# A change to a kernel

A Trainium2 kernel in raw Bass. Each change is traced through the code before it is run; then its result is given, and at the end why.

## The inputs

From the reference program:

~~~python
kernel_name = 'mk_adj_resnorm_d4_adj_r2_64a9f6'
~~~

The reference program's inputs, by name, type and shape:

~~~text
x: float32 [64, 128, 128]
adj: int32 [64, 128, 128]
nodemask: float32 [64, 128]
L0_gnn_W_fwd: float32 [128, 128]
L0_gnn_W_bwd: float32 [128, 128]
L0_gnn_W_loop: float32 [128, 128]
L0_gnn_Wg_fwd: float32 [128, 128]
L0_gnn_Wg_bwd: float32 [128, 128]
L0_gnn_Wg_loop: float32 [128, 128]
L0_gnn_b_fwd: float32 [39, 128]
L0_gnn_b_bwd: float32 [39, 128]
L0_gnn_b_loop: float32 [1, 128]
L0_gnn_bg_fwd: float32 [39, 128]
L0_gnn_bg_bwd: float32 [39, 128]
L0_gnn_bg_loop: float32 [1, 128]
L1_gnn_W: float32 [128, 128]
L1_gnn_a_1: float32 [128, 1]
L1_gnn_a_2: float32 [128, 1]
L1_gnn_a_12: float32 [128, 128]
L1_gnn_W_1: float32 [128, 128]
L1_gnn_W_2: float32 [128, 128]
L2_gnn_Wq: float32 [128, 128]
L2_gnn_bq: float32 [128]
L2_gnn_Wk: float32 [128, 128]
L2_gnn_bk: float32 [128]
L2_gnn_Wv: float32 [128, 128]
L2_gnn_bv: float32 [128]
L2_gnn_Wo: float32 [128, 128]
L2_gnn_bo: float32 [128]
L3_gnn_W: float32 [128, 128]
L3_gnn_a: float32 [32]
~~~

## The kernel

This version passes the check below. Parts that the changes do not touch are left out, as marked.

~~~python
from contextlib import ExitStack
import concourse.bass as bass
from concourse import mybir
F32 = mybir.dt.float32
BF16 = mybir.dt.bfloat16
I32 = mybir.dt.int32
ALU = mybir.AluOpType
ACT = mybir.ActivationFunctionType
AX = mybir.AxisListType
GRAPHS, N, D = 64, 128, 128
G = 4
BATCHES = GRAPHS // G
W = G * D
HEADS = 8
HD = D // HEADS
HP = 32
HQ = 4
UNITS = G * HEADS // HQ
ALPHA = 0.2
EPS = 1e-5
MASKED = -1e30
REL_LAST = 40
RELS = REL_LAST - 1
def need(eng, sem, value):
    if not isinstance(value, int) or value > 0:
        eng.wait_ge(sem, value)
def need_or(eng, sem, value, before, count):
    if isinstance(value, int) and value <= 0:
        eng.wait_ge(before, count)
    else:
        eng.wait_ge(sem, value)
def real(b):
    return not isinstance(b, int) or 0 <= b < BATCHES
def every_batch(eng, body, before=False, after=0):
    for b in range(-1 if before else 0, 4):
        body(b, b % 2, b // 2)
    with eng.Fori(2, BATCHES // 2 - 1) as turn:
        body(2 * turn, 0, turn)
        body(2 * turn + 1, 1, turn)
    for b in range(BATCHES - 2, BATCHES + after):
        body(b, b % 2, b // 2)
def later_layers(eng, layer1, layer2, layer3, last):
    every_batch(eng, layer1, after=1)
    layer2(-1, 1, -1)
    layer1(BATCHES + 1, 1, BATCHES // 2)
    every_batch(eng, layer2)
    for u in range(UNITS):
        layer2(BATCHES, 0, BATCHES // 2, (u,))
        layer3(-1, 1, -1, (u,))
    every_batch(eng, layer3, after=last)
def build(nc, t, out, layers=4):
    ctx = ExitStack()
    with ctx:
        def sb(name, shape, dt=F32):
            return ctx.enter_context(nc.sbuf_tensor(name, shape, dt))
        sems = {}
        def sem(name):
            if name not in sems:
                sems[name] = ctx.enter_context(nc.semaphore(name))
            return sems[name]
        bank = [ctx.enter_context(nc.psum_tensor(f"bank{i}", [128, 512], F32)) for i in range(8)]
        def cols(i, n=D):
            return slice(i * n, i * n + n)
# ... lines 64 to 69 left out
        NAT = ["L0_gnn_W_loop", "L0_gnn_Wg_loop", "L1_gnn_W", "L1_gnn_a_12", "L2_gnn_Wq", "L2_gnn_Wk",
# ... lines 71 to 102 left out
        X = sb("X", [128, GRAPHS * D])
# ... lines 104 to 134 left out
        P = [sb(f"P{i}", [128, HQ * N]) for i in range(4)]
# ... lines 136 to 141 left out
        oT = [sb(f"oT{i}", [128, 2 * N]) for i in range(2)]
        eT = [sb(f"eT{s}", [128, W], BF16) for s in range(2)]
        er = sb("er", [128, G * 2 * HEADS])
        ep = sb("ep", [128, G * 128], BF16)
        block = ctx.enter_context(nc.Block())
        def v3(ap, a):
            return ap.rearrange("p (a c) -> p a c", a=a)
        def over(ap, shape):
            return ap.broadcast_to(shape)
        def x_of(b):
            return X[:, bass.ts(b, W)]
        def adj_of(b):
            return adj[:, bass.ts(b, W)]
        def heads_of(mask, b, g):
            return mask[:, bass.ts(G * b + g, N)].unsqueeze(1).broadcast_to([128, HQ, N])
        prep = []
        def add(dst, lhsT, rhs=None, after=-1):
            prep.append((dst, lhsT, rhs, after))
            return len(prep) - 1
# ... lines 161 to 177 left out
        def prep_dve(dve, steps):
            for i in steps:
                dst = prep[i][0]
                dve.wait_ge(sem("prep_mm"), i + 1)
                nc.vector.tensor_copy(dst, bank[4 + i % 4][:, 0:dst.shape[-1]]).then_inc(sem("prep"), 1)
# ... lines 183 to 201 left out
        STEPS = GRAPHS * (RELS + 1)
        def if_general(eng, body):
            eng.wait_ge(sem("flag_set"), 1)
            value = eng.value_load(flag[0:1, 0:1], min_val=0, max_val=1)
            with eng.If(value > 0):
                eng.wait_ge(sem("L0_norm_done"), BATCHES)
                body(eng)
                eng.wait_ge(sem("G_kept"), 16 * GRAPHS)
        def general_steps(eng, step, bias=None):
            step(0, 0, True, 0)
            with eng.Fori(1, GRAPHS) as g:
                step(g, g, True, 0)
            with eng.Fori(0, RELS) as r:
                if bias:
                    bias(r)
                with eng.Fori(0, GRAPHS) as g:
                    step(GRAPHS * (r + 1) + g, g, False, r)
        def general_sync(sp):
            def body(sp):
                def bias(r):
                    sp.wait_ge(sem("G_hg"), GRAPHS * (r + 1))
                    for i, n in enumerate(("b_fwd", "bg_fwd", "b_bwd", "bg_bwd")):
                        src = t[f"L0_gnn_{n}"][bass.ds(r, 1), :].rearrange("a d -> (a d)").partition_broadcast(128)
                        sp.dma_start(gbias[:, cols(i)], src).then_inc(sem("G_bias"), 16)
                def load(i, g, loop, r):
                    need(sp, sem("G_sum"), i)
                    sp.dma_start(gx, t["x"][bass.ds(g, 1)].rearrange("g n d -> (g n) d")).then_inc(sem("G_x"), 16)
                    sp.dma_start(ga, t["adj"][bass.ds(g, 1)].rearrange("g n d -> (g n) d")).then_inc(sem("G_adj"), 16)
                general_steps(sp, load, bias)
                def again(g):
                    sp.wait_ge(sem("G_sum"), STEPS)
                    need(sp, sem("G_y"), g)
                    sp.dma_start(gx, t["x"][bass.ds(g, 1)].rearrange("g n d -> (g n) d")).then_inc(sem("G_x"), 16)
                    sp.wait_ge(sem("G_norm"), g + 1)
                    sp.dma_start(X[:, bass.ts(g, D)], xn[0][:, 0:D]).then_inc(sem("G_kept"), 16)
# ... lines 237 to 251 left out
                def bias(r):
                    dve.wait_ge(sem("G_onehot"), GRAPHS * (r + 1))
                    dve.wait_ge(sem("G_bias"), 64 * (r + 1))
                    nc.vector.tensor_scalar(rel[:], rel[:], 1.0, None, ALU.add).then_inc(sem("G_rel"), 1)
# ... lines 256 to 298 left out
        def general_act(act):
            def body(act):
                def step(i, g, loop, r):
                    act.wait_ge(sem("G_hg"), i + 1)
                    gate = v3(ghg, 4)[:, 1:(2 if loop else 4):2, :]
                    nc.scalar.activation(gate, gate, ACT.Sigmoid).then_inc(sem("G_gate"), 1)
                general_steps(act, step)
            if_general(act, body)
# ... lines 307 to 331 left out
            def body(pool):
                def norm(g):
                    need(pool, sem("G_kept"), 16 * g)
                    pool.wait_ge(sem("G_stats"), g + 1)
                    nc.gpsimd.tensor_tensor(gln[:, 2:3], gln[:, 1:2], neghalf[:, 0:1], ALU.pow)
                    pool.drain()
                    nc.gpsimd.tensor_scalar(xn[0][:, 0:D], yb[0][:, 0:D], gln[:, 0:1], gln[:, 2:3], ALU.add, ALU.mult)\
                      .then_inc(sem("G_norm"), 1)
                norm(0)
                with pool.Fori(1, GRAPHS) as g:
                    norm(g)
            if_general(pool, body)
        @block.sync
        def _(sp):
            def load(b, s, turn):
                need(sp, sem(f"adj_loaded{s}"), 16 * turn)
                need(sp, sem(f"x_loaded{s}"), 16 * turn)
                sp.dma_start(v3(x_of(b), G), t["x"][bass.ts(b, G)].rearrange("g n d -> n g d"))\
                  .then_inc(sem(f"x_loaded{s}"), 16)
                sp.dma_start(v3(adj_of(b), G), t["adj"][bass.ts(b, G)].rearrange("g n m -> n g m"))\
                  .then_inc(sem(f"adj_loaded{s}"), 16)
            def stage0(b, s, turn):
                sp.wait_ge(sem(f"x_loaded{s}"), 16 * (turn + 1))
                need(sp, sem("L0_xT_mm"), b - 1)
                sp.dma_start(xs[s][:], x_of(b)).then_inc(sem(f"L0_staged{s}"), 16)
            def layer0(b, s, turn):
                if real(b + 2):
                    load(b + 2, s, turn + 1)
                if real(b + 1):
                    stage0(b + 1, 1 - s, turn + s)
                if real(b - 4):
                    keep(0, b - 4, s, turn - 2)
            def keep(L, b, s, turn):
                sp.wait_ge(sem(f"L{L}_norm_done"), b + 1)
                if L < layers - 1:
                    sp.dma_start(x_of(b), xn[s][:]).then_inc(sem(f"L{L}_kept{s}"), 16)
                else:
                    sp.dma_start(out[bass.ts(b, G)].rearrange("g n d -> n g d"), v3(xn[s][:], G))\
                      .then_inc(sem(f"L{L}_kept{s}"), 16)
            def layer(L, lag):
                def both(b, s, turn):
                    if real(b) and (L == 1 or not isinstance(b, int) or b >= 2):
                        stage(L)(b, s, turn)
                    if isinstance(b, int) and BATCHES <= b < BATCHES + 2 and L < 3:
                        stage(L + 1)(b - BATCHES, s, 0)
                    if real(b - lag):
                        keep(L, b - lag, (s + lag) % 2, turn)
                every_batch(sp, both, after=lag)
            def stage(L):
                def load(b, s, turn):
                    if isinstance(b, int) and b < 2:
                        sp.wait_ge(sem(f"L{L - 1}_xT_mm"), BATCHES - 1 + b)
                        free = None
                    else:
                        free = sp.snap(b - 1)
                        sp.wait_ge(sem(f"L{L}_xT_mm"), free)
                    sp.wait_ge(sem(f"L{L - 1}_kept{s}"), 16 * (turn + 1))
                    sp.dma_start(xs[s][:], x_of(b)).then_inc(sem(f"L{L}_staged{s}"), 16)
                return load
            load(0, 0, 0)
            every_batch(sp, layer0, before=True, after=4)
            general_sync(sp)
            for L in (1, 2, 3):
                layer(L, lag=4)
            for s in range(2):
                sp.wait_ge(sem(f"L{layers - 1}_kept{s}"), 16 * BATCHES // 2)
        def norm_pow(pool, L, b, s, turn):
            if isinstance(b, int) and b < 2:
                if L > 0:
                    pool.wait_ge(sem(f"L{L - 1}_kept{s}"), 16 * BATCHES // 2)
            else:
                pool.wait_ge(sem(f"L{L}_kept{s}"), 16 * turn)
            pool.wait_ge(sem(f"L{L}_stats_done"), b + 1)
            nc.gpsimd.tensor_tensor(ln[s][:, 2 * G:3 * G], ln[s][:, G:2 * G], neghalf[:], ALU.pow)
            pool.drain()
        def norm_scale(L, s, graphs):
            for g in graphs:
                last = nc.gpsimd.tensor_scalar(xn[s][:, cols(g)], yb[s][:, cols(g)], ln[s][:, g:g + 1],
                                               ln[s][:, 2 * G + g:2 * G + g + 1], ALU.add, ALU.mult)
            if g == G - 1:
                last.then_inc(sem(f"L{L}_norm_done"), 1)
        def norm_pool(pool, L, b, s, turn):
            norm_pow(pool, L, b, s, turn)
            norm_scale(L, s, range(G))
        def y_slot_free(dve, L, b):
            if isinstance(b, int) and b < 2:
                if L > 0:
                    dve.wait_ge(sem(f"L{L - 1}_norm_done"), BATCHES - 1 + b)
            else:
                dve.wait_ge(sem(f"L{L}_norm_done"), b - 1)
        def stats_nodes(dve, L, b, s, graphs):
            dve.wait_ge(sem(f"L{L}_y_done"), b + 1)
            for g in graphs:
                nc.vector.bn_stats(bn[s][:, cols(g, 6)], yb[s][:, cols(g)])
        def stats_done(dve, L, s):
            dve.drain()
            for g in range(G):
                nc.vector.bn_aggr(mv[s][:, cols(g, 2)], bn[s][:, cols(g, 6)])
            dve.drain()
            m = v3(mv[s][:], G)
            nc.vector.tensor_scalar(ln[s][:, 0:G], m[:, :, 0], -1.0, None, ALU.mult)
            nc.vector.tensor_scalar(ln[s][:, G:2 * G], m[:, :, 1], EPS, None, ALU.add)\
              .then_inc(sem(f"L{L}_stats_done"), 1)
        def stats_dve(dve, L, b, s):
            stats_nodes(dve, L, b, s, range(G))
            stats_done(dve, L, s)
        @block.gpsimd
        def _(pool):
            nc.gpsimd.memset(identf[:], 0.0)
            nc.gpsimd.memset(ones[:], 1.0)
            nc.gpsimd.memset(minus_one[:], -1.0)
            nc.gpsimd.memset(sel1[:], 0.0)
            nc.gpsimd.memset(sel2[:], 0.0)
            nc.gpsimd.memset(headmask[:], 1.0)
            nc.gpsimd.memset(neghalf[:], -0.5).then_inc(sem("pool_set"), 1)
            steps = 1
            pool.wait_ge(sem("pool_set"), steps)
            def select(out_, pattern, base, op=ALU.not_equal, fill=1.0, step=1):
                nonlocal steps
                nc.gpsimd.affine_select(out=out_, in_=out_, compare_op=op, fill=fill, base=base,
                                        pattern=pattern, channel_multiplier=step).then_inc(sem("pool_set"), 1)
                steps += 1
                pool.wait_ge(sem("pool_set"), steps)
            select(identf[:], [[-1, 128]], 0)
            nc.gpsimd.tensor_copy(identb[:], identf[:]).then_inc(sem("ident"), 1)
            select(headmask[:], [[-HD, HEADS]], 0, ALU.is_ge, 0.0)
            select(headmask[:], [[HD, HEADS]], HD - 1, ALU.is_ge, 0.0, -1)
            for part in range(3):
                select(sel2[:].rearrange("p (h c) -> p h c", h=HEADS), [[-1, HEADS], [0, 128]], -32 * part)
                select(sel1[:].rearrange("p (h c) -> p h c", h=HEADS), [[-1, HEADS], [0, 128]], -32 * part - HEADS)
            nc.gpsimd.memset(ep[:], 0.0).then_inc(sem("pool_ready"), 1)
            every_batch(pool, lambda b, s, turn: norm_pool(pool, 0, b, s, turn))
            general_pool(pool)
            def layer1(b, s, turn):
                if isinstance(b, int) and b == BATCHES - 1:
                    layer2(-1, 1, -1)
                norm_pool(pool, 1, b, s, turn)
            if True:
                def layer2(b, s, turn):
                    if real(b + 1):
                        pool.wait_ge(sem("L2_k"), b + 2)
                        need(pool, sem("L2_s_mm"), UNITS * b)
                        nc.gpsimd.tensor_tensor(kexp[:, cols((1 - s) * HEADS, W)], kT[:],
                                                headmask[:, 0:1].broadcast_to([128, W]), ALU.mult)
                        for h in range(1, HEADS):
                            last = nc.gpsimd.tensor_scalar(kexp[:, cols((1 - s) * HEADS + h, W)], kT[:],
                                                           headmask[:, h:h + 1], 1.0, ALU.mult, ALU.mult)
                        last.then_inc(sem("L2_kexp"), 1)
                    if real(b - 1):
                        norm_pool(pool, 2, b - 1, 1 - s, turn - 1 + s)
                every_batch(pool, layer1)
                every_batch(pool, layer2, after=1)
            if True:
                def layer3(b, s, turn):
                    for u in range(UNITS):
                        if real(b):
                            pool.wait_ge(sem("L3_max"), UNITS * b + u + 1)
                            nc.gpsimd.tensor_tensor(v3(P[u % 4][:], HQ), v3(P[u % 4][:], HQ),
                                                    nmx[u % 4][:].unsqueeze(2).broadcast_to([128, HQ, N]), ALU.add)\
                              .then_inc(sem("L3_less_max"), 1)
                        if real(b - 2):
                            if u == 5:
                                norm_pow(pool, 3, b - 2, s, turn - 1)
                            if u >= 6:
                                norm_scale(3, s, (2 * (u - 6), 2 * (u - 6) + 1))
                every_batch(pool, layer3, after=2)
        @block.scalar
        def _(act):
            def row(ap, n):
                return ap.rearrange("a n -> (a n)").partition_broadcast(128) if len(ap.shape) == 2 else ap.partition_broadcast(128)
            def col(ap):
                return ap.rearrange("n a -> n a") if len(ap.shape) == 2 else ap.unsqueeze(1)
            for dst, src in ((nat["L0_gnn_W_loop"], t["L0_gnn_W_loop"][:, :]), (nat["L0_gnn_Wg_loop"], t["L0_gnn_Wg_loop"][:, :]),
                             (hg_bias[:, 0:D], row(t["L0_gnn_b_loop"], D)), (hg_bias[:, D:2 * D], row(t["L0_gnn_bg_loop"], D))):
                act.dma_start(dst, src).then_inc(sem("L0_params"), 16)
            loads = [(nat[n], t[n][:, :]) for n in NAT[2:]]
            loads += [(a_cols[:, 0:1], col(t["L1_gnn_a_1"])), (a_cols[:, 1:2], col(t["L1_gnn_a_2"])),
                      (w12[:, 0:D], t["L1_gnn_W_1"][:, :]), (w12[:, D:2 * D], t["L1_gnn_W_2"][:, :]),
                      (qk_bias[:, 0:1], col(t["L2_gnn_bq"])), (qk_bias[:, 1:2], col(t["L2_gnn_bk"])),
                      (bv_row[:], row(t["L2_gnn_bv"], D)), (bo_row[:], row(t["L2_gnn_bo"], D)),
                      (a3_row[:], row(t["L3_gnn_a"], 2 * HD))]
            sems["n_params"] = 16 * len(loads)
            act.wait_ge(sem("pool_set"), 1)
            def layer0(b, s, turn):
                if real(b + 1):
                    act.wait_ge(sem("L0_xT_mm"), b + 2)
                    need(act, sem("L0_hg_mm"), b)
                    nc.scalar.copy(xT[1 - s][:], bank[0][:]).then_inc(sem("L0_xT"), 1)
                if real(b):
                    act.wait_ge(sem(f"adj_loaded{s}"), 16 * (turn + 1))
                    need(act, sem("L0_top"), b - 1)
                    nc.scalar.activation(elu[s][:], adj_of(b), ACT.Relu, bias=minus_one[:],
                                         accum_out=top[:, bass.ds(b, 1)]).then_inc(sem("L0_top"), 1)
                    act.wait_ge(sem("L0_hg_mm"), b + 1)
                    need(act, sem("L0_vals"), b - 1)
                    for i in range(2):
                        last = nc.scalar.activation(v3(hg[s][:, cols(i, 2 * D)], 2),
                                                    v3(bank[1 + 3 * s + i][:], 4)[:, 1:4:2, :], ACT.Sigmoid)
                    last.then_inc(sem("L0_gate"), 1)
                    if isinstance(b, int) and b < 4:
                        share = -(-len(loads) // 4)
                        for dst, src in loads[b * share:(b + 1) * share]:
                            act.dma_start(dst, src).then_inc(sem("params"), 16)
            every_batch(act, layer0, before=True)
            act.wait_ge(sem("params"), 16 * len(loads))
            nc.scalar.mul(qk_bias[:, 2:3], qk_bias[:, 0:1], HD ** -0.5).then_inc(sem("bq_scaled"), 1)
            general_act(act)
            def layer1(b, s, turn):
                if real(b - 1):
                    act.wait_ge(sem("L1_max"), b)
                    need(act, sem("L1_pT_mm"), b - 2)
                    for g in range(G):
                        last = nc.scalar.activation(e1[1 - s][:, cols(g)], lk[1 - s][:, cols(g)], ACT.Exp,
                                                    bias=nm1[1 - s][:, g:g + 1], accum_out=den1[1 - s][:, g:g + 1])
                    last.then_inc(sem("L1_exp"), 1)
                if real(b - 2):
                    act.wait_ge(sem("L1_z_mm"), b - 1)
                    need(act, sem("L1_y_done"), b - 3)
                    nc.scalar.activation(elu[s][:], bank[6][:], ACT.Relu, scale=-1.0).then_inc(sem("L1_neg"), 1)
                    act.wait_ge(sem("L1_neg"), b - 1)
                    nc.scalar.activation(elu[s][:], elu[s][:], ACT.Exp, scale=-1.0).then_inc(sem("L1_elu_exp"), 1)
                if real(b):
                    act.wait_ge(sem("L1_u_mm"), b + 1)
                    nc.scalar.activation(uT[s], bank[1][:], ACT.Identity, bias=wa1[:, 0:1]).then_inc(sem("L1_uT"), 1)
                    act.wait_ge(sem("L1_y2_mm"), b + 1)
                    nc.scalar.copy(y2[s], bank[3][:]).then_inc(sem("L1_y2"), 1)
                if real(b - 1):
                    act.wait_ge(sem("L1_pT_mm"), b)
                    need(act, sem("L1_z_mm"), b - 2)
                    nc.scalar.copy(pT1[1 - s][:], bank[4][:]).then_inc(sem("L1_pT"), 1)
                if real(b):
                    act.wait_ge(sem("L1_logits_mm"), b + 1)
                    need(act, sem("L1_leaky"), b - 1)
                    nc.scalar.mul(small_t[s][:], bank[2][:], ALPHA).then_inc(sem("L1_scaled"), 1)
            def copy_pT(L, b, u, lag):
                bb, uu = b + (u - lag) // UNITS, (u - lag) % UNITS
                if real(bb):
                    act.wait_ge(sem(f"L{L}_pT_mm"), UNITS * bb + uu + 1)
                    need(act, sem(f"L{L}_pv_mm"), UNITS * bb + uu - 1)
                    nc.scalar.copy(pT[uu % 2][:], bank[2 + uu % 2][:]).then_inc(sem(f"L{L}_pT"), 1)
            def copy_oT(L, b, u, lag):
                if (u - lag) % 2 == 0:
                    bb, g = b + (u - lag) // UNITS, (u - lag) % UNITS // 2
                    if real(bb):
                        act.wait_ge(sem(f"L{L}_pv_mm"), UNITS * bb + 2 * g + 2)
                        need(act, sem(f"L{L}_out_mm"), G * bb + g - 1)
                        nc.scalar.copy(oT[g % 2][:], bank[6][:, cols(g % 2, 2 * N)]).then_inc(sem(f"L{L}_oT"), 1)
            def layer2(b, s, turn, units=range(UNITS)):
                for u in units:
                    if u == 6 and real(b + 1):
                        act.wait_ge(sem("L2_q_mm"), b + 2)
                        need(act, sem("L2_s_mm"), UNITS * b)
                        nc.scalar.activation(qT[1 - s], bank[4][:], ACT.Identity, bias=qk_bias[:, 2:3],
                                             scale=HD ** -0.5).then_inc(sem("L2_q"), 1)
                    copy_oT(2, b, u, 5)
                    if real(b):
                        U = UNITS * b + u
                        act.wait_ge(sem("L2_max"), U + 1)
                        need(act, sem("L2_pT_mm"), U - 3)
                        for j in range(HQ):
                            last = nc.scalar.activation(P[u % 4][:, cols(j)], bank[u % 2][:, cols(j)], ACT.Exp,
                                                        bias=nmx[u % 4][:, j:j + 1], accum_out=den[u % 4][:, j:j + 1])
                        last.then_inc(sem("L2_exp"), 1)
                    copy_pT(2, b, u, 2)
            def layer3(b, s, turn, units=range(UNITS)):
                for u in units:
                    copy_oT(3, b, u, 6)
                    if real(b):
                        U = UNITS * b + u
                        act.wait_ge(sem("L3_s_mm"), U + 1)
                        need(act, sem("L3_leaky"), U - 1)
                        nc.scalar.mul(t3[u % 2][:], bank[u % 2][:], ALPHA).then_inc(sem("L3_scaled"), 1)
                    bb, uu = b + (u - 2) // UNITS, (u - 2) % UNITS
                    if real(bb):
                        act.wait_ge(sem("L3_less_max"), UNITS * bb + uu + 1)
                        nc.scalar.activation(P[uu % 4][:], P[uu % 4][:], ACT.Exp).then_inc(sem("L3_exp"), 1)
                    copy_pT(3, b, u, 3)
                    if real(b + 1):
                        if u == 1:
                            act.wait_ge(sem("L3_xT_mm"), b + 2)
                            need(act, sem("L3_wh_mm"), b + 1)
                            nc.scalar.copy(xT[1 - s][:], bank[4][:]).then_inc(sem("L3_xT"), 1)
                        if u == 5:
                            act.wait_ge(sem("L3_split"), 6 * (b + 1) + 1)
                            need(act, sem("L3_pv_mm"), UNITS * b)
                            for i in range(2):
                                last = nc.scalar.copy(
                                    vx[1 - s][:, cols(i, 2 * HEADS * HP)].rearrange("p (g h c) -> p g h c", g=2, h=HEADS)[:, :, :, 0:HD],
                                    v3(bank[4 + i][:], 2)[:, :, 0:D].rearrange("p g (h c) -> p g h c", h=HEADS))
                            last.then_inc(sem("L3_wh"), 1)
                        if u == 7:
                            act.wait_ge(sem("L3_eT_mm"), b + 2)
                            need(act, sem("L3_s_mm"), UNITS * b)
                            nc.scalar.copy(eT[1 - s][:], bank[5][:].bitcast(BF16)[:, 0:W]).then_inc(sem("L3_eT"), 1)
            later_layers(act, layer1, layer2, layer3, last=1)
        @block.vector
        def _(dve):
            nc.vector.memset(bias3[:], 0.0)
            for s in range(2):
                nc.vector.memset(vx[s][:], 0.0)
            nc.vector.memset(wo_pad[:], 0.0).then_inc(sem("dve_set"), 1)
            dve.wait_ge(sem("dve_set"), 1)
            for s in range(2):
                nc.vector.memset(vx[s][:].rearrange("p (a c) -> p a c", c=HP)[:, :, HD:HD + 1], 1.0)
            prep_dve(dve, range(first))
            dve.wait_ge(sem("L0_params"), 64)
            rest = hg_bias
            for part in range(3):
                row = slice(32 * part, 32 * part + 1)
                nc.vector.tensor_copy(bias_part[:], rest[:]).then_inc(sem("bias_split"), 1)
                dve.wait_ge(sem("bias_split"), 2 * part + 1)
                for i in range(2):
                    nc.vector.tensor_copy(bias3[row, cols(i, 2 * D)], bias_part[row, :])
                nc.vector.tensor_tensor(bias_rest[:], rest[:], bias_part[:], ALU.subtract).then_inc(sem("bias_split"), 1)
                dve.wait_ge(sem("bias_split"), 2 * part + 2)
                rest = bias_rest
            def layer0(b, s, turn):
                if real(b):
                    dve.wait_ge(sem(f"adj_loaded{s}"), 16 * (turn + 1))
                    need(dve, sem("L0_z_mm"), b - 1)
                    nc.vector.tensor_scalar(loopm[s][:], adj_of(b), 1.0, None, ALU.is_equal)
                    nc.vector.tensor_scalar(mask1[:, bass.ts(b, W)], adj_of(b), 0.0, MASKED, ALU.is_le, ALU.mult)
                    nc.vector.tensor_scalar(mask2[:, bass.ts(b, W)], adj_of(b), 0.0, MASKED, ALU.is_equal, ALU.mult)
                    dve.wait_ge(sem("L0_gate"), b + 1)
                    for i in range(2):
                        last = nc.vector.tensor_tensor(v3(vals[s][:, cols(i, 2 * D)], 2), v3(bank[1 + 3 * s + i][:], 4)[:, 0:4:2, :],
                                                       v3(hg[s][:, cols(i, 2 * D)], 2), ALU.mult)
                    last.then_inc(sem("L0_vals"), 1)
                if real(b - 1):
                    dve.wait_ge(sem("L0_z_mm"), b)
                    y_slot_free(dve, 0, b - 1)
                    nc.vector.scalar_tensor_tensor(yb[1 - s][:], bank[3][:], 0.0, x_of(b - 1), ALU.max, ALU.add)\
                      .then_inc(sem("L0_y_done"), 1)
                    stats_dve(dve, 0, b - 1, 1 - s)
            every_batch(dve, layer0, after=1)
            dve.wait_ge(sem("L0_top"), BATCHES)
            nc.vector.tensor_reduce(topmost[:], top[:], AX.X, ALU.max).then_inc(sem("top_set"), 1)
            dve.wait_ge(sem("params"), sems["n_params"])
            nc.vector.tensor_copy(v3(wo_pad[:], HEADS)[:, :, 0:HD], v3(nat["L2_gnn_Wo"], HEADS))\
              .then_inc(sem("wo_padded"), 1)
            for half in range(2):
                nc.vector.tensor_tensor(v3(a3_prod[:, cols(half)], HEADS), v3(nat["L3_gnn_W"], HEADS),
                                        a3_row[:, cols(half, HD)].unsqueeze(1).broadcast_to([128, HEADS, HD]), ALU.mult)\
                  .then_inc(sem("dve_set"), 1)
            nc.vector.tensor_copy(wh_w[:, 0:D], nat["L3_gnn_W"])
            dve.wait_ge(sem("dve_set"), 3)
            nc.vector.tensor_reduce(a3_sum[:], v3(a3_prod[:], 2 * HEADS), AX.X, ALU.add).then_inc(sem("dve_set"), 1)
            dve.wait_ge(sem("dve_set"), 4)
            nc.vector.tensor_copy(wh_w[:, D:D + HEADS], a3_sum[:, HEADS:2 * HEADS])
            nc.vector.tensor_copy(wh_w[:, D + HEADS:], a3_sum[:, 0:HEADS])
            prep_dve(dve, range(first, len(prep)))
            general_dve(dve)
            def layer1(b, s, turn):
                if real(b):
                    dve.wait_ge(sem("L1_xT_mm"), b + 1)
                    need(dve, sem("L1_z_mm"), b - 1)
                    nc.vector.tensor_copy(xT[s][:], bank[0][:]).then_inc(sem("L1_xT"), 1)
                if real(b - 1):
                    dve.wait_ge(sem("L1_exp"), b)
                    nc.vector.reciprocal(rd1[1 - s][:], den1[1 - s][:]).then_inc(sem("L1_rden"), 1)
                    dve.wait_ge(sem("L1_rden"), b)
                    nc.vector.tensor_tensor(v3(e1[1 - s][:], G), v3(e1[1 - s][:], G),
                                            rd1[1 - s][:].unsqueeze(2).broadcast_to([128, G, N]),
                                            ALU.mult).then_inc(sem("L1_p"), 1)
                if real(b - 2):
                    dve.wait_ge(sem("L1_elu_exp"), b - 1)
                    nc.vector.scalar_tensor_tensor(elu[s][:], bank[6][:], 0.0, elu[s][:], ALU.max, ALU.add)\
                      .then_inc(sem("L1_elu"), 1)
                    y_slot_free(dve, 1, b - 2)
                    dve.wait_ge(sem("L1_elu"), b - 1)
                    nc.vector.scalar_tensor_tensor(yb[s][:], elu[s][:], -1.0, x_of(b - 2), ALU.add, ALU.add)\
                      .then_inc(sem("L1_y_done"), 1)
                    stats_dve(dve, 1, b - 2, s)
                if real(b):
                    dve.wait_ge(sem("L1_scaled"), b + 1)
                    need(dve, sem("L1_exp"), b - 1)
                    nc.vector.tensor_tensor(lk[s][:], bank[2][:], small_t[s][:], ALU.max).then_inc(sem("L1_leaky"), 1)
                    dve.wait_ge(sem("L1_leaky"), b + 1)
                    nc.vector.tensor_reduce(nm1[s][:], v3(lk[s][:], G), AX.X, ALU.max, negate=True).then_inc(sem("L1_max"), 1)
            def layer2(b, s, turn, units=range(UNITS)):
                for u in units:
                    if real(b):
                        U = UNITS * b + u
                        dve.wait_ge(sem("L2_s_mm"), U + 1)
                        need(dve, sem("L2_exp"), U - 3)
                        nc.vector.tensor_reduce(nmx[u % 4][:], v3(bank[u % 2][:], HQ), AX.X, ALU.max, negate=True)\
                          .then_inc(sem("L2_max"), 1)
                    if u == 2 and real(b + 1):
                        dve.wait_ge(sem("L2_xT_mm"), b + 2)
                        need(dve, sem("L2_v_mm"), b)
                        nc.vector.tensor_copy(xT[1 - s][:], bank[4][:]).then_inc(sem("L2_xT"), 1)
                    if u == 4 and real(b + 1):
                        dve.wait_ge(sem("L2_k_mm"), b + 2)
                        need(dve, sem("L2_kexp"), b + 1)
                        nc.vector.tensor_scalar(kT[:], bank[5][:], qk_bias[:, 1:2], None, ALU.add).then_inc(sem("L2_k"), 1)
                    if u == 0 and real(b):
                        dve.wait_ge(sem("L2_v_mm"), b + 1)
                        need(dve, sem("L2_pv_mm"), UNITS * (b - 1))
                        nc.vector.tensor_tensor(
                            vx[s][:].rearrange("p (g h c) -> p g h c", g=G, h=HEADS)[:, :, :, 0:HD],
                            bank[5][:].rearrange("p (g h c) -> p g h c", g=G, h=HEADS),
                            bv_row[:].rearrange("p (h c) -> p h c", h=HEADS).unsqueeze(1).broadcast_to([128, G, HEADS, HD]),
                            ALU.add).then_inc(sem("L2_v"), 1)
                    bb, uu = b + (u - 1) // UNITS, (u - 1) % UNITS
                    if real(bb):
                        U = UNITS * bb + uu
                        dve.wait_ge(sem("L2_exp"), U + 1)
                        nc.vector.reciprocal(rd[uu % 4][:], den[uu % 4][:]).then_inc(sem("L2_rden"), 1)
                        dve.wait_ge(sem("L2_rden"), U + 1)
                        nc.vector.tensor_tensor(v3(P[uu % 4][:], HQ), v3(P[uu % 4][:], HQ),
                                                rd[uu % 4][:].unsqueeze(2).broadcast_to([128, HQ, N]), ALU.mult)\
                          .then_inc(sem("L2_p"), 1)
                    if u == 5 and real(b - 1):
                        dve.wait_ge(sem("L2_out_mm"), G * b)
                        y_slot_free(dve, 2, b - 1)
                        nc.vector.tensor_tensor(v3(yb[1 - s][:], G), v3(bank[7][:], G),
                                                bo_row[:].unsqueeze(1).broadcast_to([128, G, D]), ALU.add)\
                          .then_inc(sem("L2_out"), 1)
                        dve.wait_ge(sem("L2_out"), b)
                        nc.vector.tensor_tensor(yb[1 - s][:], yb[1 - s][:], x_of(b - 1), ALU.add)\
                          .then_inc(sem("L2_y_done"), 1)
                    if u == 6 and real(b - 1):
                        stats_dve(dve, 2, b - 1, 1 - s)
            def split_e(dve, b, n):
                def part(k):
                    return v3(ep[:], G)[:, :, 32 * k:32 * k + 2 * HEADS]
                rest = v3(er[:], G)
                if n == 0:
                    dve.wait_ge(sem("L3_wh_mm"), b + 1)
                    for i in range(2):
                        last = nc.vector.tensor_copy(rest[:, 2 * i:2 * i + 2, :], v3(bank[4 + i][:], 2)[:, :, D:D + 2 * HEADS])
                else:
                    dve.wait_ge(sem("L3_split"), 6 * b + n)
                    if n == 1:
                        need(dve, sem("L3_eT_mm"), b)
                    if n % 2 == 1:
                        last = nc.vector.tensor_copy(part(n // 2), rest)
                    else:
                        last = nc.vector.tensor_tensor(rest, rest, part(n // 2 - 1), ALU.subtract)
                last.then_inc(sem("L3_split"), 1)
            def layer3(b, s, turn, units=range(UNITS)):
                for u in units:
                    if real(b):
                        U = UNITS * b + u
                        dve.wait_ge(sem("L3_scaled"), U + 1)
                        need(dve, sem("L3_pT_mm"), U - 3)
                        nc.vector.tensor_tensor(P[u % 4][:], bank[u % 2][:], t3[u % 2][:], ALU.max)\
                          .then_inc(sem("L3_leaky"), 1)
                    if u in (3, 4, 5) and real(b + 1):
                        split_e(dve, b + 1, 2 * u - 5)
                    if real(b):
                        dve.wait_ge(sem("L3_leaky"), U + 1)
                        need(dve, sem("L3_less_max"), U - 3)
                        nc.vector.tensor_reduce(nmx[u % 4][:], v3(P[u % 4][:], HQ), AX.X, ALU.max, negate=True)\
                          .then_inc(sem("L3_max"), 1)
                    if u in (2, 3, 4) and real(b + 1):
                        split_e(dve, b + 1, 2 * u - 4)
                    if u % 2 == 0:
                        bb, g = b + (u - 8) // UNITS, u // 2
                        if real(bb):
                            o = bank[7][:, cols(g % 2, 2 * N)].rearrange("p (h c) -> p h c", h=HEADS)
                            dve.wait_ge(sem("L3_out_mm"), G * bb + g + 1)
                            if g == 0:
                                y_slot_free(dve, 3, bb)
                            nc.vector.reciprocal(rd3[g % 2][:], o[:, :, HD]).then_inc(sem("L3_rden"), 1)
                            dve.wait_ge(sem("L3_rden"), G * bb + g + 1)
                            nc.vector.tensor_tensor(v3(yb[1 - s][:, cols(g)], HEADS), o[:, :, 0:HD],
                                                    rd3[g % 2][:].unsqueeze(2).broadcast_to([128, HEADS, HD]), ALU.mult)\
                              .then_inc(sem("L3_out"), 1)
                    if u == 7 and real(b - 1):
                        dve.wait_ge(sem("L3_out"), G * b)
                        nc.vector.tensor_tensor(yb[1 - s][:], yb[1 - s][:], x_of(b - 1), ALU.add)\
                          .then_inc(sem("L3_y_done"), 1)
                    if real(b - 2):
                        if u == 1:
                            stats_nodes(dve, 3, b - 2, s, (0, 1))
                        if u == 3:
                            stats_nodes(dve, 3, b - 2, s, (2, 3))
                        if u == 5:
                            stats_done(dve, 3, s)
            later_layers(dve, layer1, layer2, layer3, last=2)
        @block.tensor
        def _(pe):
            mm = nc.tensor.matmul
            pe.wait_ge(sem("ident"), 1)
            pe.wait_ge(sem("L0_params"), 64)
            prep_pe(pe, range(first))
            def transposes(dst, src, n):
                for i in range(n):
                    last = nc.tensor.transpose(dst[:, cols(i)], src[:, cols(i)], identf[:])
                return last
            def layer0(b, s, turn):
                if real(b):
                    pe.wait_ge(sem("L0_xT"), b + 1)
                    need(pe, sem("L0_vals"), b - 1)
                    if isinstance(b, int) and b == 0:
                        pe.wait_ge(sem("bias_split"), 6)
                    for i in range(2):
                        mm(bank[1 + 3 * s + i][:], ones[:], bias3[:], start=True, stop=False)
                        for g in range(2):
                            last = mm(bank[1 + 3 * s + i][:, cols(g, 2 * D)], xT[s][:, cols(2 * i + g)], hg_w["loop"][:],
                                      start=False, stop=g == 1)
                    last.then_inc(sem("L0_hg_mm"), 1)
                if real(b + 1):
                    pe.wait_ge(sem(f"L0_staged{1 - s}"), 16 * (turn + 1 if s == 0 else turn + 2))
                    need(pe, sem("L0_xT"), b + 1)
                    transposes(bank[0], xs[1 - s], G).then_inc(sem("L0_xT_mm"), 1)
                if real(b - 1):
                    pe.wait_ge(sem("L0_vals"), b)
                    need(pe, sem("L0_y_done"), b - 1)
                    for g in range(G):
                        last = mm(bank[3][:, cols(g)], loopm[1 - s][:, cols(g)], vals[1 - s][:, cols(g)], start=True, stop=True)
                    last.then_inc(sem("L0_z_mm"), 1)
            every_batch(pe, layer0, before=True, after=1)
            pe.wait_ge(sem("params"), sems["n_params"])
            pe.wait_ge(sem("wo_padded"), 1)
            prep_pe(pe, range(first, len(prep)))
            pe.wait_ge(sem("pool_ready"), 1)
            general_pe(pe)
            def layer1(b, s, turn):
                if real(b - 2):
                    pe.wait_ge(sem("L1_pT"), b - 1)
                    need(pe, sem("L1_elu"), b - 2)
                    for g in range(G):
                        mm(bank[6][:, cols(g)], xT[s][:, cols(g)], w12[:, 0:D], start=True, stop=False)
                        last = mm(bank[6][:, cols(g)], pT1[s][:, cols(g)], y2[s][:, cols(g)], start=False, stop=True)
                    last.then_inc(sem("L1_z_mm"), 1)
                if real(b):
                    pe.wait_ge(sem(f"L1_staged{s}"), 16 * (turn + 1))
                    need(pe, sem("L1_xT"), b)
                    transposes(bank[0], xs[s], G).then_inc(sem("L1_xT_mm"), 1)
                    pe.wait_ge(sem("L1_xT"), b + 1)
                    need(pe, sem("L1_uT"), b)
                    mm(bank[1][:], bil[:], xT[s][:], start=True, stop=True).then_inc(sem("L1_u_mm"), 1)
                    need_or(pe, sem("L1_y2"), b, sem("L0_y_done"), BATCHES)
                    for g in range(G):
                        last = mm(bank[3][:, cols(g)], xT[s][:, cols(g)], w12[:, D:2 * D], start=True, stop=True)
                    last.then_inc(sem("L1_y2_mm"), 1)
                if real(b - 1):
                    pe.wait_ge(sem("L1_p"), b)
                    need(pe, sem("L1_pT"), b - 1)
                    transposes(bank[4], e1[1 - s], G).then_inc(sem("L1_pT_mm"), 1)
                if real(b):
                    need(pe, sem("L1_leaky"), b)
                    mm(bank[2][:], identb[:], mask1[:, bass.ts(b, W)], start=True, stop=False)
                    for g in range(G):
                        mm(bank[2][:, cols(g)], xT[s][:, cols(g)], wa2[:], start=False, stop=False)
                    pe.wait_ge(sem("L1_uT"), b + 1)
                    for g in range(G):
                        last = mm(bank[2][:, cols(g)], uT[s][:, cols(g)], xT[s][:, cols(g)], start=False, stop=g == G - 1)
                    last.then_inc(sem("L1_logits_mm"), 1)
            def transpose_p(L, b, u, lag, ready):
                bb, uu = b + (u - lag) // UNITS, (u - lag) % UNITS
                if real(bb):
                    U = UNITS * bb + uu
                    pe.wait_ge(sem(ready), U + 1)
                    need(pe, sem(f"L{L}_pT"), U - 1)
                    transposes(bank[2 + uu % 2], P[uu % 4], HQ).then_inc(sem(f"L{L}_pT_mm"), 1)
            def p_times_v(L, b, s, u, lag):
                bb, uu = b + (u - lag) // UNITS, (u - lag) % UNITS
                ss = (s + (u - lag) // UNITS) % 2
                if real(bb):
                    g, hq = uu // 2, uu % 2
                    pe.wait_ge(sem(f"L{L}_pT"), UNITS * bb + uu + 1)
                    if hq == 0:
                        need_or(pe, sem(f"L{L}_oT"), G * bb + g, sem("L1_elu"), BATCHES)
                    if uu == 0:
                        pe.wait_ge(sem("L2_v" if L == 2 else "L3_wh"), bb + 1)
                    for j in range(HQ):
                        last = mm(bank[6][HP * j:HP * j + HP, cols(2 * (g % 2) + hq)],
                                  vx[ss][:, cols(HEADS * g + HQ * hq + j, HP)], pT[uu % 2][:, cols(j)],
                                  start=True, stop=True)
                    last.then_inc(sem(f"L{L}_pv_mm"), 1)
            def layer2(b, s, turn, units=range(UNITS)):
                for u in units:
                    if real(b):
                        U = UNITS * b + u
                        g, hq = u // 2, u % 2
                        if u == 0:
                            pe.wait_ge(sem("L2_q"), b + 1)
                            pe.wait_ge(sem("L2_kexp"), b + 1)
                        need(pe, sem("L2_exp"), U - 1)
                        mm(bank[u % 2][:], identb[:], heads_of(mask2, b, g), start=True, stop=False)
                        kh = v3(kexp[:, cols(s, HEADS * W)], HEADS)[:, HQ * hq:HQ * hq + HQ, cols(g)]
                        mm(bank[u % 2][:], qT[s][:, cols(g)], kh, start=False, stop=True).then_inc(sem("L2_s_mm"), 1)
                    if real(b + 1):
                        if u == 1:
                            pe.wait_ge(sem(f"L2_staged{1 - s}"), 16 * (turn + 1 if s == 0 else turn + 2))
                            need_or(pe, sem("L2_q"), b + 1, sem("L1_pT"), BATCHES)
                            transposes(bank[4], xs[1 - s], G).then_inc(sem("L2_xT_mm"), 1)
                        if u == 3:
                            pe.wait_ge(sem("L2_xT"), b + 2)
                            need(pe, sem("L2_v"), b + 1)
                            mm(bank[5][:], kT_w[:], xT[1 - s][:], start=True, stop=True).then_inc(sem("L2_k_mm"), 1)
                        if u == 5:
                            mm(bank[4][:], qT_w[:], xT[1 - s][:], start=True, stop=True).then_inc(sem("L2_q_mm"), 1)
                        if u == 7:
                            pe.wait_ge(sem("L2_k"), b + 2)
                            for g in range(G):
                                last = mm(bank[5][:, cols(g)], xT[1 - s][:, cols(g)], vT_w[:], start=True, stop=True)
                            last.then_inc(sem("L2_v_mm"), 1)
                    if u % 2 == 0:
                        bb, g = b + (u - 6) // UNITS, (u - 6) % UNITS // 2
                        if real(bb):
                            pe.wait_ge(sem("L2_oT"), G * bb + g + 1)
                            if g == 0:
                                need(pe, sem("L2_out"), bb)
                            for hq in range(2):
                                last = mm(bank[7][:, cols(g)], oT[g % 2][:, cols(hq)], woT_pad[:, cols(hq)],
                                          start=hq == 0, stop=hq == 1)
                            last.then_inc(sem("L2_out_mm"), 1)
                    transpose_p(2, b, u, 2, "L2_p")
                    p_times_v(2, b, s, u, 3)
            def layer3(b, s, turn, units=range(UNITS)):
                for u in units:
                    if real(b):
                        U = UNITS * b + u
                        g, hq = u // 2, u % 2
                        if u == 0:
                            pe.wait_ge(sem("L3_eT"), b + 1)
                        need(pe, sem("L3_leaky"), U - 1)
                        mm(bank[u % 2][:], identb[:], heads_of(mask2, b, g), start=True, stop=False)
                        mm(bank[u % 2][:], eT[s][:, cols(g)], sel1[:, cols(hq, HQ * 128)], start=False, stop=False)
                        for j in range(HQ):
                            last = mm(bank[u % 2][:, cols(j)], sel2[:, cols(HQ * hq + j)], eT[s][:, cols(g)],
                                      start=False, stop=j == HQ - 1)
                        last.then_inc(sem("L3_s_mm"), 1)
                    transpose_p(3, b, u, 3, "L3_exp")
                    if real(b + 1):
                        if u == 0:
                            pe.wait_ge(sem(f"L3_staged{1 - s}"), 16 * (turn + 1 if s == 0 else turn + 2))
                            need(pe, sem("L3_wh"), b + 1)
                            transposes(bank[4], xs[1 - s], G).then_inc(sem("L3_xT_mm"), 1)
                        if u == 2:
                            pe.wait_ge(sem("L3_xT"), b + 2)
                            need(pe, sem("L3_eT"), b + 1)
                            for g in range(G):
                                last = mm(v3(bank[4 + g // 2][:], 2)[:, g % 2, 0:D + 2 * HEADS], xT[1 - s][:, cols(g)], wh_w[:],
                                          start=True, stop=True)
                            last.then_inc(sem("L3_wh_mm"), 1)
                        if u == 6:
                            pe.wait_ge(sem("L3_split"), 6 * (b + 2))
                            pe.wait_ge(sem("L3_wh"), b + 2)
                            for g in range(G):
                                last = nc.tensor.transpose(bank[5][:].bitcast(BF16)[:, cols(g)], ep[:, cols(g)], identb[:])
                            last.then_inc(sem("L3_eT_mm"), 1)
                    p_times_v(3, b, s, u, 4)
                    if u % 2 == 1:
                        bb, g = b + (u - 7) // UNITS, (u - 7) % UNITS // 2
                        if real(bb):
                            pe.wait_ge(sem("L3_oT"), G * bb + g + 1)
                            need_or(pe, sem("L3_out"), G * bb + g, sem("L2_out"), BATCHES)
                            transposes(bank[7][:, cols(g % 2, 2 * N)], oT[g % 2], 2).then_inc(sem("L3_out_mm"), 1)
            later_layers(pe, layer1, layer2, layer3, last=1)
def kernel(**inputs):
    import numpy as np
    import concourse.bacc as bacc
    from concourse.bass_utils import run_bass_kernel_spmd
    nc = bacc.Bacc("TRN2", target_bir_lowering=False, num_devices=1)
    arrays, handles = {}, {}
    for name, value in inputs.items():
        a = np.ascontiguousarray(value)
        arrays[f"in_{name}"] = a
        handles[name] = nc.dram_tensor(f"in_{name}", a.shape, mybir.dt.from_np(a.dtype), kind="ExternalInput").ap()
    out = nc.dram_tensor("out", (GRAPHS, N, D), F32, kind="ExternalOutput").ap()
    build(nc, handles, out)
    result = run_bass_kernel_spmd(nc, [arrays], core_ids=[0])
    return result.results[0]["out"]
~~~

## The check

Each version is built for the chip and then run in the instruction-level simulator with its race detector on. The run must end, and the outputs must be finite and agree with the reference within bounds. A version can fail by a data race, a semaphore race, a deadlock, NaN or inf, wrong values, a read of memory that it has not written, or a refusal by the build. The simulator fills memory that was never written with NaN and refuses most reads of bytes that still belong to an earlier tile.

## Change 1, to the kernel above

~~~diff
--- before.py
+++ after.py
@@ -595,7 +595,6 @@
                     copy_pT(2, b, u, 2)
             def layer3(b, s, turn, units=range(UNITS)):
                 for u in units:
-                    copy_oT(3, b, u, 6)
                     if real(b):
                         U = UNITS * b + u
                         act.wait_ge(sem("L3_s_mm"), U + 1)
@@ -606,6 +605,7 @@
                         act.wait_ge(sem("L3_less_max"), UNITS * bb + uu + 1)
                         nc.scalar.activation(P[uu % 4][:], P[uu % 4][:], ACT.Exp).then_inc(sem("L3_exp"), 1)
                     copy_pT(3, b, u, 3)
+                    copy_oT(3, b, u, 6)
                     if real(b + 1):
                         if u == 1:
                             act.wait_ge(sem("L3_xT_mm"), b + 2)
@@ -786,8 +786,8 @@
                           .then_inc(sem("L3_max"), 1)
                     if u in (2, 3, 4) and real(b + 1):
                         split_e(dve, b + 1, 2 * u - 4)
-                    if u % 2 == 0:
-                        bb, g = b + (u - 8) // UNITS, u // 2
+                    if u % 2 == 1:
+                        bb, g = b + (u - 9) // UNITS, u // 2
                         if real(bb):
                             o = bank[7][:, cols(g % 2, 2 * N)].rearrange("p (h c) -> p h c", h=HEADS)
                             dve.wait_ge(sem("L3_out_mm"), G * bb + g + 1)
@@ -803,11 +803,11 @@
                         nc.vector.tensor_tensor(yb[1 - s][:], yb[1 - s][:], x_of(b - 1), ALU.add)\
                           .then_inc(sem("L3_y_done"), 1)
                     if real(b - 2):
-                        if u == 1:
+                        if u == 0:
                             stats_nodes(dve, 3, b - 2, s, (0, 1))
-                        if u == 3:
+                        if u == 2:
                             stats_nodes(dve, 3, b - 2, s, (2, 3))
-                        if u == 5:
+                        if u == 4:
                             stats_done(dve, 3, s)
             later_layers(dve, layer1, layer2, layer3, last=2)
         @block.tensor
@@ -956,7 +956,7 @@
                             last = mm(bank[u % 2][:, cols(j)], sel2[:, cols(HQ * hq + j)], eT[s][:, cols(g)],
                                       start=False, stop=j == HQ - 1)
                         last.then_inc(sem("L3_s_mm"), 1)
-                    transpose_p(3, b, u, 3, "L3_exp")
+                    transpose_p(3, b, u, 4, "L3_exp")
                     if real(b + 1):
                         if u == 0:
                             pe.wait_ge(sem(f"L3_staged{1 - s}"), 16 * (turn + 1 if s == 0 else turn + 2))
@@ -975,9 +975,9 @@
                             for g in range(G):
                                 last = nc.tensor.transpose(bank[5][:].bitcast(BF16)[:, cols(g)], ep[:, cols(g)], identb[:])
                             last.then_inc(sem("L3_eT_mm"), 1)
-                    p_times_v(3, b, s, u, 4)
-                    if u % 2 == 1:
-                        bb, g = b + (u - 7) // UNITS, (u - 7) % UNITS // 2
+                    p_times_v(3, b, s, u, 5)
+                    if u % 2 == 0:
+                        bb, g = b + (u - 8) // UNITS, (u - 8) % UNITS // 2
                         if real(bb):
                             pe.wait_ge(sem("L3_oT"), G * bb + g + 1)
                             need_or(pe, sem("L3_out"), G * bb + g, sem("L2_out"), BATCHES)
~~~

### Trace

1. The hunks in order.
   - ACT layer3: `copy_oT(3, b, u, 6)` moves from the head of a step to just after `copy_pT(3, b, u, 3)`. It touches bank 6, oT, L3_pv_mm, L3_out_mm, L3_oT.
   - DVE layer3: the division runs at odd u with `bb, g = b + (u - 9) // UNITS, u // 2`. It touches bank 7, rd3, yb, L3_out_mm, L3_rden, L3_out.
   - DVE layer3: the statistics move from u = 1, 3, 5 to u = 0, 2, 4. They touch yb, bn, mv, ln, L3_y_done, L3_stats_done.
   - PE layer3: `transpose_p` lag 3 becomes 4. It touches P, banks 2 and 3, L3_exp, L3_pT, L3_pT_mm.
   - PE layer3: `p_times_v` lag 4 becomes 5 (vx, pT, bank 6, L3_pv_mm). The output transposes move from odd u, lag 7, to even u, lag 8 (oT, bank 7, L3_out_mm).

2. Index coverage of the division. u = 1, 3, 5, 7 gives (u-9)//8 = -1 each time and g = 0, 1, 2, 3. All four graphs of batch b-1 are divided in body b, into `yb[1 - s]`. The u = 7 add waits `L3_out >= G * b` and comes after the g = 3 division in program order. In the final body b = 16 (DVE `last=2`), batch 15 is divided. Coverage is complete.

3. Index coverage on PE. Output transposes at u = 0, 2, 4, 6 give bb = b-1 and g = 0, 1, 2, 3. `p_times_v` with lag 5 has u = 0..4 handling units 3..7 of b-1 and u = 5..7 handling units 0..2 of b; `ss` follows the same quotient. With `last=1` the body b = 16 finishes units 3..7 of batch 15. `transpose_p` lag 4: u = 0..3 handles units 4..7 of b-1, u = 4..7 handles units 0..3 of b. Nothing is dropped or doubled.

4. Statistics. At body b, u = 0, `stats_nodes` waits `L3_y_done >= b - 1`, whose increment is the u = 7 add of body b-1. It reads `yb[s]`, while the division in body b writes `yb[1 - s]`. `stats_done` at u = 4 writes ln[s]; the Pool's reads of ln[s] for batch b-4 are covered by `y_slot_free(dve, 3, b-2)` in body b-1, which waited for `L3_norm_done >= b-3`. `dve.drain()` stands between bn_stats and bn_aggr. No race here.

5. Could bank 7 or bank 6 be reused too early? For output group h, PE waits `need_or(pe, sem("L3_out"), G * bb + g, ...)`, so group h-1 has been divided. That division is at DVE step 2h+7 and the transposes at PE step 2h+8, so the distance is also workable. For bank 6, `p_times_v` with hq = 0 waits for L3_oT to reach its group, so the ACT copy of the preceding group is finished first. Both guards are on values, and both hold under the new lags.

6. Does moved `copy_oT` lock with `p_times_v`? Number steps W = 8b + u. ACT step W copies units W-6 and W-5 for even W; it needs pv(W-5), issued in PE step W. PE step W needs pT(W-5), which ACT wrote in step W-2. An hq = 0 product at PE step W needs the oT copy of ACT step W-1, which now stands behind `copy_pT` of unit W-4; that unit's transpose is at PE step W, ahead of the product. This pair by itself makes progress.

7. Now `copy_pT` against the new transpose lag. ACT step W calls `copy_pT(3, b, u, 3)`, which executes `act.wait_ge(sem(f"L{L}_pT_mm"), UNITS * bb + uu + 1)` for unit W-3. PE transposes unit W-3 in step W+1, one step later than ACT's own number; before the change it was step W. So ACT at step W is blocked until PE has passed everything that stands before `transpose_p` in step W+1. Question: does PE meet, before that point, a wait that only a later part of ACT step W satisfies?

8. Before `transpose_p` in a PE step stand `need(pe, sem("L3_leaky"), U - 1)`, the score matmuls, and at u = 0 the line `pe.wait_ge(sem("L3_eT"), b + 1)`. For step W+1 the leaky wait asks for unit W-1, which needs only `L3_scaled` of step W-1 from ACT. That one is harmless. The waits for xT (u = 2) and for L3_wh (u = 6) stand after `transpose_p` in their steps, and ACT supplies them in its steps 1 and 5 after copies whose transposes are already issued at PE u = 2 and u = 6. Those close too.

9. The u = 0 wait remains. L3_eT is incremented only in ACT's `if u == 7:` branch: `nc.scalar.copy(eT[1 - s][:], ...).then_inc(sem("L3_eT"), 1)`, which comes after `copy_pT(3, b, u, 3)` in the same step. By hand:
   - ACT body b = -1, u = 7: `copy_pT` has bb = -1, not real, so it is skipped. The eT copy runs after PE's u = 6 transposes, and L3_eT becomes 1.
   - PE body b = 0, u = 0: waits L3_eT >= 1, passes. Steps u = 4..7 transpose units 0..3, so L3_pT_mm reaches 4.
   - ACT body b = 0, u = 7: `copy_pT(3, 0, 7, 3)` gives bb = 0, uu = 4, hence a wait for L3_pT_mm >= 5.
   - PE: unit 4 of batch 0 is `transpose_p(3, 1, 0, 4, ...)`, bb = 1 + (-4)//8 = 0, uu = 4. It stands in body b = 1, u = 0, behind `pe.wait_ge(sem("L3_eT"), 2)`.
   - L3_eT becomes 2 only at ACT body 0, u = 7, after the `copy_pT` that is waiting.

10. Is there an escape by reordering? A wait on each queue blocks what follows on it: ACT is strict FIFO by the Trainium skill's page on TensorE, and that page allows only LDWEIGHTS to be pulled ahead on PE, not the transposes' matmuls. The semaphores have no other producers: L3_pT_mm comes from `transpose_p(3, ...)` alone and L3_eT from that copy alone. The cycle is ACT waiting for L3_pT_mm 5, held by PE, which waits for L3_eT 2, held by ACT.

11. Remaining places. The P slots are guarded by `need(dve, sem("L3_pT_mm"), U - 3)`: leaky U waits for the transpose of U-4 at PE step U, after s_mm(U), so no cycle arises there. The vx overwrite at ACT u = 5 waits `L3_pv_mm >= UNITS * b`, met at PE u = 4. The left-out parts (general_dve, general_pe, prep_pe and the like) add no layer 3 producer visible here and run before layer 3.

12. Weighing. Ordering guards stay intact, so no race or wrong value is met before the stop. The ACT/PE cycle at the boundary of batches 0 and 1 of layer 3 follows from program order on every schedule. The forecast is a hang in layer 3, with DVE, Pool and SP eventually stalled behind it.

Verdict before the run: it deadlocks (chance of passing: 2 in 100).

### Result

The version deadlocked.

~~~text
DeadlockException: Deadlock detected!
simulate(): machine quiescent with 17 timeline(s) still parked — deadlock:
  core 0 I-2417: parked on SemWait { wait: SyncWait { sync_type: semaphore, id: 194, ant_name: Some("L3_pT_mm"), wait_mode: sem_ge_imm, wait_value: Some(5), wait_reg: None }, receive_overhead_ns: 4 }
  core 0 I-4677: parked on SemWait { wait: SyncWait { sync_type: semaphore, id: 192, ant_name: Some("L3_scaled"), wait_mode: sem_ge_imm, wait_value: Some(9), wait_reg: None }, receive_overhead_ns: 11 }
  core 0 I-7591: parked on SemWait { wait: SyncWait { sync_type: semaphore, id: 190, ant_name: Some("L3_eT"), wait_mode: sem_ge_imm, wait_value: Some(2), wait_reg: None }, receive_overhead_ns: 12 }
  core 0 I-9127: parked on SemWait { wait: SyncWait { sync_type: semaphore, id: 133, ant_name: Some("L3_xT_mm"), wait_mode: sem_ge_reg, wait_value: None, wait_reg: Some("SP_tmp_484") }, receive_overhead_ns: 0 }
  core 0 I-974: parked on SemWait { wait: SyncWait { sync_type: semaphore, id: 147, ant_name: Some("L3_max"), wait_mode: sem_ge_imm, wait_value: Some(9), wait_reg: None }, receive_overhead_ns: 35 }
[cut]
~~~

## Trying a fix

Step 9 found it: I-2417 is ACT waiting for L3_pT_mm 5, I-7591 is PE waiting for L3_eT 2; the cut list's L3_scaled, L3_max and L3_xT_mm waits are downstream. Transposing before the eT wait breaks the cycle and keeps lag 4.

~~~diff
--- before.py
+++ after.py
@@ -945,4 +945,5 @@
             def layer3(b, s, turn, units=range(UNITS)):
                 for u in units:
+                    transpose_p(3, b, u, 4, "L3_exp")
                     if real(b):
                         U = UNITS * b + u
@@ -957,5 +958,4 @@
                                       start=False, stop=j == HQ - 1)
                         last.then_inc(sem("L3_s_mm"), 1)
-                    transpose_p(3, b, u, 4, "L3_exp")
                     if real(b + 1):
                         if u == 0:
~~~

ACT step W now needs only the head of PE step W+1. That head waits for exp from ACT step W-1 and an older pT copy, while PE step W needs ACT only through step W-1. The eT copy can therefore follow. Bank 2 and 3, P and pT guards keep their counts. The remaining risk is a second fault hidden at the layer boundary or in the moved statistics; the recount of both finds none. Chance of passing: 92 in 100.

The patched version passed the check.

The run confirms that the cycle is gone and that the new lags and moved statistics pass to the end, though not on a chip (not run). The patch cures the fault. It gives up issuing a step's score matmuls ahead of its transposes, so they now also wait for `L3_exp` and `L3_pT`. Only at u = 0 did an `L3_eT` wait stand ahead of `transpose_p`, so moving the call ahead there alone is another place to mend; no run tested that.

## Why change 1 failed

The rule comes from the code: two queues lock when each is blocked at a wait whose only producer stands behind the other's wait. In the starting kernel the lag of 3 put the transpose of unit 4 at body 0, u = 7, ahead of the `L3_eT` wait. The Trainium skill lets the tensor queue pull ahead only weight loads, so a chip would hang too (not run).

The trace in hindsight. The forecast was right, and step 9 decided it. Step 7 had asked the right question and step 8 cleared the other waits.

One slip, without effect: step 2 says "In the final body b = 16 (DVE `last=2`)". With `after=2` the last loop is `range(14, 18)`, so the final vector body is 17. Batch 15 is indeed divided in body 16.

The first result confirms step 12's stalled queues but could not test steps 4, 5 and 11 on races past the stop. The patched version keeps those lags and moves and passed with the race detector on. Step 11 notes the left-out parts, but the finding does not rest on them.

To carry over. When work moves later in one engine's queue, as when a pipeline lag grows, check each wait that now precedes the moved work, and whether its producer stands behind a wait for that same work, directly or through further queues.
